# A change to a kernel

A Trainium2 kernel in raw Bass. Each change is traced through the code before it is run; then its result is given, and at the end why.

## The inputs

From the reference program:

~~~python
kernel_name = 'mk_decoder_preln_d1_seqx_r8_05e152'
~~~

The reference program's inputs, by name, type and shape:

~~~text
x: float32 [32, 128, 128]
ctx_1024: float32 [32, 128, 128]
L0_attn_w_qkv: float32 [384, 128]
L0_attn_w_out: float32 [128, 128]
L0_xattn_Wq: float32 [128, 128]
L0_xattn_bq: float32 [128]
L0_xattn_Wk: float32 [128, 128]
L0_xattn_bk: float32 [128]
L0_xattn_Wv: float32 [128, 128]
L0_xattn_bv: float32 [128]
L0_xattn_Wo: float32 [128, 128]
L0_xattn_bo: float32 [128]
L0_ffn_gate_w: float32 [128, 8]
L0_ffn_w1: float32 [8, 128, 512]
L0_ffn_w2: float32 [8, 512, 128]
~~~

## The kernel

This version passes the check below. Parts that the changes do not touch are left out, as marked.

~~~python
import math
import numpy as np
import concourse.bass as bass
from concourse import mybir
P = 128
B = 32
HEADS, HD = 16, 8
BLK = 32
NBLK = P // BLK
G = 4
NG = HEADS // G
WIN = 2 * BLK
PAIRS = HEADS // 2
VC = 2 * HD + 2
SELF_WINDOW, CROSS_WINDOW = 32, 16
SCALE = 1.0 / math.sqrt(HD)
EPS = 1e-5
MASKED = -1e30
E, F, TOPK = 8, 512, 2
FC = F // P
TOKENS = B * P
CAP = TOKENS + P
ROW = P + 4
SLOTS = (TOKENS * TOPK + E * (P - 1)) // P
U = 8
BLOCKS = -(-SLOTS // U) * U
C_IDENT = 0
C_COS = C_IDENT + P
C_SIN = C_COS + 2 * P
C_MASKS = C_SIN + 2 * P
C_HEAD = C_MASKS + 2 * WIN
C_GROUP = C_HEAD + G
C_BEFORE = C_GROUP + NG
C_IOTA = C_BEFORE + P
C_ROWNO = C_IOTA + E
C_REGION = C_ROWNO + 1
C_BLOCKNO = C_REGION + E
C_END = C_BLOCKNO + BLOCKS
KEYS_OF = [(0, None), (0, 1), (2, 1), (2, 3)]
BLOCK_ORDER = (0, 2, 1, 3)
# ... lines 41 to 53 left out
        for slot in range(2):
# ... lines 55 to 73 left out
def build(nc, x_in, ctxT_in, consts_in, wself_in, wcross_in, cols_in, rows_in, gate_in, w1_in, w2_in, out, parts=3):
    from contextlib import ExitStack
    F32, BF16, I32, U32 = mybir.dt.float32, mybir.dt.bfloat16, mybir.dt.int32, mybir.dt.uint32
    ALU, ACT, AX = mybir.AluOpType, mybir.ActivationFunctionType, mybir.AxisListType
    ctx = ExitStack()
    with ctx:
        def sb(name, shape, dt=F32):
            return ctx.enter_context(nc.sbuf_tensor(name, shape, dt))
        def pb(name):
            return ctx.enter_context(nc.psum_tensor(name, [P, 512], F32))
        def sem(name):
            return ctx.enter_context(nc.semaphore(name))
        sent = nc.dram_tensor("sent_rows", [(E + 1) * CAP, ROW], F32, kind="Internal").ap()
        results = nc.dram_tensor("expert_results", [TOPK * TOKENS, P], F32, kind="Internal").ap()
# ... lines 88 to 92 left out
        rows = sb("rows", [P, 2 * P])
# ... lines 94 to 101 left out
        mean_var = sb("mean_var", [P, 2, 2])
# ... lines 103 to 105 left out
        rstd = sb("rstd", [P, 2])
# ... lines 107 to 119 left out
        att = sb("att", [P, P])
        attT = sb("attT", [P, P])
        p_scores = [pb("p_scores0"), pb("p_scores1")]
        p_probsT = [pb("p_probsT0"), pb("p_probsT1")]
        p_qk, p_v, p_att, p_misc = pb("p_qk"), pb("p_v"), pb("p_att"), pb("p_misc")
        p_xT, p_attT, p_proj = p_misc[:, 0:P], p_misc[:, P:2 * P], p_misc[:, 2 * P:3 * P]
        row = sb("row", [P, 2, TOPK, ROW])
        xn3 = sb("xn3", [P, 2, P])
        x3T = sb("x3T", [P, P])
        logits = sb("logits", [P, 2, E])
        top = sb("top", [P, 2, 8])
        top_at = sb("top_at", [P, 2, 8], U32)
        top_atf = sb("top_atf", [P, 2, TOPK])
        ratio = sb("ratio", [P, 2, 1])
        ratio1 = sb("ratio1", [P, 2, 1])
        onehot = sb("onehot", [P, 2 * TOPK, E])
        begin = sb("begin", [P, E])
        place = sb("place", [P, 2 * TOPK, E])
        mine = sb("mine", [P, 2 * TOPK, E])
        slot_f = sb("slot_f", [P, 2 * TOPK])
        slot_u = sb("slot_u", [P, 2, TOPK], U32)
        result_no = sb("result_no", [P, 2, TOPK])
        pad_row = sb("pad_row", [P, ROW])
        pad_f = sb("pad_f", [P, E + 1])
        pad_u = sb("pad_u", [P, E + 1], U32)
        count_i = sb("count_i", [P, E], I32)
        nblocks_i = sb("nblocks_i", [P, E], I32)
# ... lines 147 to 152 left out
        p_x3T = p_qk[:, 3 * P:4 * P]
# ... lines 154 to 161 left out
        CH = 4
# ... lines 163 to 168 left out
        s_ctx = [sem(f"ctx_loaded{i}") for i in range(2)]
        s_stats, s_mv, s_ve, s_rstd = sem("stats_made"), sem("mean_var_made"), sem("var_eps_made"), sem("rstd_made")
        s_xn, s_xTraw, s_xT = sem("xn_made"), sem("xT_in_psum"), sem("xT_made")
        s_bo = sem("bo_added")
# ... lines 173 to 177 left out
        s_attraw, s_inv, s_att = sem("att_in_psum"), sem("sums_inverted"), sem("att_made")
        s_aTraw, s_aT, s_proj, s_res = sem("attT_in_psum"), sem("attT_made"), sem("proj_in_psum"), sem("x_updated")
        s_st3, s_xn3, s_x3Traw, s_x3T = sem("stats3_made"), sem("xn3_made"), sem("x3T_in_psum"), sem("x3T_made")
        s_rows, s_gate, s_ratio = sem("rows_filled"), sem("gate_in_psum"), sem("ratio_made")
        s_choose, s_onehot, s_placed = sem("choosing_steps"), sem("onehot_made"), sem("places_in_psum")
        s_place, s_slot, s_begun = sem("placing_steps"), sem("slots_made"), sem("begin_moved")
        s_sent = [sem(f"rows_sent{i}") for i in range(2)]
        s_pads, s_padsent, s_table, s_tab = sem("pads_made"), sem("pads_sent"), sem("table_steps"), sem("table_made")
        s_got = [sem(f"rows_got{i}") for i in range(U)]
        s_back = [sem(f"results_sent{i}") for i in range(U)]
        s_gTraw, s_gT, s_up, s_gelu = sem("gotT_in_psum"), sem("gotT_made"), sem("hidden_in_psum"), sem("hidden_made")
        s_hTraw, s_hT, s_down, s_y = sem("hiddenT_in_psum"), sem("hiddenT_made"), sem("y_in_psum"), sem("y_weighted")
        s_read = [sem(f"results_read{i}") for i in range(2)]
        s_plain = sem("waits_standing_alone")
        s_sum, s_out = sem("results_added"), sem("out_written")
        block = ctx.enter_context(nc.Block())
        def cv(at, n):
            return consts[:, at:at + n]
        def x_of(n):
            return x[:, bass.ts(n, P)]
        ident = cv(C_IDENT, P)
        def key_step(j):
            first, second = KEYS_OF[j]
            at = BLOCK_ORDER.index(first)
            return at, (NBLK if second is None else BLOCK_ORDER.index(second)) - at
        def pair_of_blocks(tile, j):
            at, step = key_step(j)
            n = tile.ndim if hasattr(tile, "ndim") else 2
            if n == 2:
                v = tile.rearrange("p (b k) -> p b k", k=BLK)
                return v[:, at:at + step + 1:step, :]
            v = tile.rearrange("p h (b k) -> p h b k", k=BLK)
            return v[:, :, at:at + step + 1:step, :]
        FIRST = -4
        SPAN = [(2, B), (8, B + 4)]
        def steps(eng, kind, step):
            loop_from, last = SPAN[kind]
            pairs = (B - 4 - loop_from) // 2
            for c in range(FIRST, loop_from):
                step(0, c)
            with eng.Fori(0, pairs) as h:
                step(h, loop_from)
                step(h, loop_from + 1)
            for c in range(loop_from + 2 * pairs, last + 1):
                step(0, c)
        def runs(h, c, lead):
            return not isinstance(h, int) or 0 <= c + lead < B
        def wait(eng, s, value):
            if not isinstance(value, int) or value > 0:
                eng.wait_ge(s, value)
        def plain(eng):
            eng.sem_inc(s_plain, 1)
        @block.sync
        def _(sp):
# ... lines 232 to 237 left out
            sp.dma_start(cols[:, :], cols_in).then_inc(s_w, 16)
            sp.dma_start(rows[:, :], rows_in.partition_broadcast(P)).then_inc(s_w, 16)
            sp.dma_start(gate[:, :], gate_in).then_inc(s_w, 16)
            for b in (4, 11, 18, 25):
# ... lines 242 to 244 left out
            for slot in range(2):
                sp.dma_start(ctxT[:, slot, :], ctxT_in[slot]).then_inc(s_ctx[slot], 16)
            if parts > 1:
              with sp.Fori(1, B // 2) as h:
                for slot in range(2):
                    sp.wait_ge(s_vraw, 2 * h + (B + slot - 1))
                    sp.dma_start(ctxT[:, slot, :], ctxT_in[bass.ds(2 * h + slot, 1)].rearrange("o p t -> (o p) t")).then_inc(s_ctx[slot], 16)
            if parts > 2:
                for slot in range(U):
                    sp.wait_ge(s_back[slot], 16 * BLOCKS // U)
                rv = results.rearrange("(n s) d -> s n d", s=P)
                ov = out.rearrange("b s d -> s b d")
                def read(t):
                    if t >= 2:
                        sp.wait_ge(s_sum, TOPK * (t - 1))
                    for k in range(TOPK):
                        sp.dma_start(back[:, t % 2, k, :, :], rv[:, k * B + t * CH:k * B + (t + 1) * CH, :]).then_inc(s_read[t % 2], 16)
# ... lines 262 to 272 left out
        def attention(kind):
            base = B * kind
            own = kind == 0
            w = wself if own else wcross
            wq, wqr, wk, wkr, wv, wo = (
                [w[:, i * P:(i + 1) * P] for i in range(6)] if own
                else [w[:, 0:P], None, w[:, P:2 * P], None, w[:, 2 * P:3 * P], w[:, 3 * P:4 * P]])
            def pe_step(h, c):
                def at(lead):
                    return 2 * h + (c + lead)
                def count(lead):
                    return 2 * h + (c + lead + base)
                if runs(h, c, 1):
                    n = count(1)
                    wait(nc.tensor, s_probs, n)
                    for half in range(2):
                        nc.tensor.matmul(p_scores[half][:, :], ident_bf[:, :],
                                         masks_bf[:, kind * WIN:(kind + 1) * WIN].unsqueeze(1).to_broadcast([P, HEADS // 2, WIN]),
                                         start=True, stop=False, skip_group_check=True)
# ... lines 292 to 299 left out
                if runs(h, c, -1):
# ... lines 301 to 304 left out
                    if runs(h, c, 2):
                        nc.tensor.wait_ge(s_xT, count(2) + 1)
                    nc.tensor.transpose(p_attT, att[:, :], ident).then_inc(s_aTraw, 1)
                if runs(h, c, 2):
                    n = count(2)
                    nc.tensor.wait_ge(s_xT, n + 1)
                    wait(nc.tensor, s_qk, n)
                    if not own and runs(h, c, -3):
                        nc.tensor.wait_ge(s_x3T, at(-3) + 1)
                    q_tokens = xnT[:, (c + 2) % 2, :].rearrange("p (lo hi k) -> p hi lo k", lo=2, k=BLK)
                    if own:
                        nc.tensor.matmul(p_qk[:, 0:P], wq, q_tokens, start=True, stop=True)
                        nc.tensor.matmul(p_qk[:, P:2 * P], wk, xnT[:, (c + 2) % 2, :], start=True, stop=True)
                        nc.tensor.matmul(p_qk[:, 2 * P:3 * P], wqr, q_tokens, start=True, stop=True)
                        nc.tensor.matmul(p_qk[:, 3 * P:4 * P], wkr, xnT[:, (c + 2) % 2, :], start=True, stop=True).then_inc(s_qkraw, 1)
                    else:
                        slot = (c + 2) % 2
                        nc.tensor.matmul(p_qk[:, 0:P], wq, q_tokens, start=True, stop=True)
                        nc.tensor.wait_ge(s_ctx[slot], 16 * h + 16 * ((c + 2) // 2 + 1))
                        nc.tensor.matmul(p_qk[:, P:2 * P], wk, ctxT[:, slot, :], start=True, stop=True).then_inc(s_qkraw, 1)
                if runs(h, c, -1):
                    n = count(-1)
                    nc.tensor.wait_ge(s_aT, n + 1)
                    nc.tensor.matmul(p_proj, attT[:, :], wo, start=True, stop=True).then_inc(s_proj, 1)
                if not own:
                    route_pe(h, c)
# ... lines 331 to 346 left out
                if runs(h, c, 3):
# ... lines 348 to 350 left out
                    wait(nc.tensor, s_res, count(0) if runs(h, c, -1) else 0)
                    nc.tensor.transpose(p_xT, xn[:, (c + 3) % 2, :], ident).then_inc(s_xTraw, 1)
                if not own and runs(h, c, -2):
                    n = at(-2)
                    nc.tensor.wait_ge(s_xn3, n + 1)
                    wait(nc.tensor, s_x3T, n)
                    if runs(h, c, 2):
                        nc.tensor.wait_ge(s_qk, count(2) + 1)
                    nc.tensor.transpose(p_x3T, xn3[:, c % 2, :], ident).then_inc(s_x3Traw, 1)
                if runs(h, c, 2):
                    n = count(2)
                    wait(nc.tensor, s_v, n)
                    src = xnT[:, (c + 2) % 2, :] if own else ctxT[:, (c + 2) % 2, :]
                    for t, j in enumerate((1, 2, 3)):
                        at0, step = key_step(j)
# ... lines 366 to 370 left out
                if runs(h, c, 0):
# ... lines 372 to 378 left out
                    for m in range(PAIRS):
                        for j in range(NBLK):
                            mm = nc.tensor.matmul(p_att[j * BLK:(j + 1) * BLK, m * VC:(m + 1) * VC],
                                                  probsT[:, m, j * BLK:(j + 1) * BLK], values[:, slot, j, m, :],
                                                  start=True, stop=True)
                    mm.then_inc(s_attraw, 1)
            def act_step(h, c):
                def count(lead):
                    return 2 * h + (c + lead + base)
                if runs(h, c, -1):
                    n = count(-1)
                    nc.scalar.wait_ge(s_aTraw, n + 1)
                    wait(nc.scalar, s_proj, n)
                    nc.scalar.copy(attT[:, :], p_attT).then_inc(s_aT, 1)
                if not own and runs(h, c, 2):
                    n = count(2)
                    nc.scalar.wait_ge(s_qkraw, n + 1)
                    wait(nc.scalar, s_spread, n)
                    nc.scalar.activation(qk[:, 1, :], p_qk[:, P:2 * P], ACT.Identity, bias=cols[:, 1:2])
                    nc.scalar.activation(qk[:, 0, :], p_qk[:, 0:P], ACT.Identity, bias=cols[:, 0:1]).then_inc(s_qk, 1)
                if runs(h, c, 0):
                    n = count(0)
                    nc.scalar.wait_ge(s_pTraw, n + 1)
                    wait(nc.scalar, s_attraw, n)
                    for half in range(2):
                        a = nc.scalar.copy(probsT[:, 4 * half:4 * half + 4, :],
                                           p_probsT[half][:, :].rearrange("p (m q) -> p m q", q=P))
                    a.then_inc(s_pT, 1)
                if runs(h, c, 1):
                    n = count(1)
                    nc.scalar.wait_ge(s_shifted, n + 1)
                    wait(nc.scalar, s_pTraw, n)
                    for half in range(2):
                        a = nc.scalar.activation(probs[:, half * 512:half * 512 + 512], p_scores[half][:, :], ACT.Exp, scale=SCALE)
                    a.then_inc(s_probs, 1)
                if runs(h, c, 3):
                    n = count(3)
                    nc.scalar.wait_ge(s_xTraw, n + 1)
                    wait(nc.scalar, s_vraw, n - 1)
                    nc.scalar.copy(xnT[:, (c + 3) % 2, :].rearrange("p (lo hi k) -> p lo hi k", lo=2, k=BLK),
                                   p_xT.rearrange("p (hi lo k) -> p lo hi k", lo=2, k=BLK)).then_inc(s_xT, 1)
                if not own:
                    fill_rows(h, c)
                    route_act(h, c)
                    ratio_act(h, c)
            def pool_step(h, c):
                def count(lead):
                    return 2 * h + (c + lead + base)
                if runs(h, c, 4) or (not own and runs(h, c, -2)):
                    n = count(4)
                    both = 1 if own else 2
                    nc.gpsimd.wait_ge(s_mv, n + 1)
                    if runs(h, c, 3):
                        wait(nc.gpsimd, s_xn, n)
                    if not own and runs(h, c, -3):
                        nc.gpsimd.wait_ge(s_xn3, 2 * h + (c - 2))
                    nc.gpsimd.tensor_tensor(var_eps[:, 0:both], mean_var[:, 0:both, 1:2].squeeze(2) if both == 1 else mean_var[:, :, 1],
                                            eps[:, 0:1].to_broadcast([P, both]), ALU.add).then_inc(s_ve, 1)
                    nc.gpsimd.wait_ge(s_ve, n + 1)
                    nc.gpsimd.tensor_tensor(rstd[:, 0:both], var_eps[:, 0:both], minus_half[:, 0:1].to_broadcast([P, both]), ALU.pow).then_inc(s_rstd, 1)
                if runs(h, c, 2):
                    n = count(2)
                    nc.gpsimd.wait_ge(s_qk, n + 1)
                    wait(nc.gpsimd, s_scores, n)
                    nc.gpsimd.tensor_tensor(k_heads[:, :, 0:P], qk[:, 1:2, :].to_broadcast([P, G, P]),
                                            cv(C_HEAD, G).unsqueeze(2).to_broadcast([P, G, P]), ALU.mult)
                    nc.gpsimd.tensor_tensor(q_groups[:, :, :], qk[:, 0:1, :].to_broadcast([P, NG, P]),
                                            cv(C_GROUP, NG).unsqueeze(2).to_broadcast([P, NG, P]), ALU.mult).then_inc(s_spread, 1)
                if not own and runs(h, c, 4):
                    nc.gpsimd.wait_ge(s_xn, count(4) + 1)
                    nc.gpsimd.tensor_tensor(x_of(2 * h + (c + 4)), x_of(2 * h + (c + 4)), rows[:, P:2 * P], ALU.add).then_inc(s_bo, 1)
                if not own:
                    route_pool(h, c)
            def dve_step(h, c):
                def at(lead):
                    return 2 * h + (c + lead)
                def count(lead):
                    return 2 * h + (c + lead + base)
                norm_now, norm3_now = runs(h, c, 4), not own and runs(h, c, -2)
                if norm_now or norm3_now:
                    n = count(4)
                    wait(nc.vector, s_rstd, n)
                    if norm_now:
                        plain(nc.vector)
                        nc.vector.bn_stats(stats[:, 0, :], x_of(at(4))).then_inc(s_stats, 1)
                    if norm3_now:
                        nc.vector.wait_ge(s_res, count(-2) + 1)
                        plain(nc.vector)
                        nc.vector.bn_stats(stats[:, 1, :], x_of(at(-2))).then_inc(s_st3, 1)
                    if norm_now:
                        nc.vector.wait_ge(s_stats, n + 1)
                        plain(nc.vector)
                        a = nc.vector.bn_aggr(mean_var[:, 0, :], stats[:, 0, :])
                    if norm3_now:
                        nc.vector.wait_ge(s_st3, at(-2) + 1)
                        plain(nc.vector)
                        a = nc.vector.bn_aggr(mean_var[:, 1, :], stats[:, 1, :])
# ... lines 476 to 484 left out
                if runs(h, c, -1):
                    n = count(-1)
                    nc.vector.wait_ge(s_proj, n + 1)
                    if not own:
                        nc.vector.wait_ge(s_bo, n - base + 1)
                    nc.vector.tensor_tensor(x_of(at(-1)), x_of(at(-1)), p_proj, ALU.add).then_inc(s_res, 1)
                if own and runs(h, c, 2):
                    n = count(2)
                    nc.vector.wait_ge(s_qkraw, n + 1)
                    wait(nc.vector, s_spread, n)
                    if True:
                        pq = p_qk[:, :].rearrange("p (t f k) -> p t f k", t=2, f=2)
                        nc.vector.tensor_tensor(turned_cos[:, :, :], pq[:, 0], cv(C_COS, 2 * P).rearrange("p (f k) -> p f k", f=2), ALU.mult)
                        nc.vector.tensor_tensor(turned_sin[:, :, :], pq[:, 1], cv(C_SIN, 2 * P).rearrange("p (f k) -> p f k", f=2), ALU.mult).then_inc(s_rot, 1)
                        nc.vector.wait_ge(s_rot, n + 1)
                        nc.vector.tensor_tensor(qk[:, :, :], turned_cos[:, :, :], turned_sin[:, :, :], ALU.add).then_inc(s_qk, 1)
                if norm_now or norm3_now:
                    n = count(4)
                    nc.vector.wait_ge(s_rstd, n + 1)
                    nc.vector.wait_ge(s_mv, n + 1)
                    if norm3_now:
                        wait(nc.vector, s_rows, at(-2) - 1)
                        a = nc.vector.tensor_scalar(xn3[:, c % 2, :], x_of(at(-2)), mean_var[:, 1, 0:1], rstd[:, 1:2],
                                                    ALU.subtract, ALU.mult).then_inc(s_xn3, 1)
                    if norm_now:
                        wait(nc.vector, s_xTraw, n - 1)
                        a = nc.vector.tensor_scalar(xn[:, c % 2, :], x_of(at(4)), mean_var[:, 0, 0:1], rstd[:, 0:1],
                                                    ALU.subtract, ALU.mult).then_inc(s_xn, 1)
                if not own:
                    route_dve_bank(h, c)
                if runs(h, c, 0):
                    n = count(0)
                    nc.vector.wait_ge(s_attraw, n + 1)
                    pairs = p_att[:, 0:PAIRS * VC].rearrange("p (m v) -> p m v", v=VC)
                    nc.vector.reciprocal(inv_sum[:, :, :], pairs[:, :, 2 * HD:VC]).then_inc(s_inv, 1)
                    nc.vector.wait_ge(s_inv, n + 1)
                    wait(nc.vector, s_aTraw, n)
                    nc.vector.tensor_tensor(att[:, :].rearrange("p (m t d) -> p m t d", t=2, d=HD),
                                            pairs[:, :, 0:2 * HD].rearrange("p m (t d) -> p m t d", t=2),
                                            inv_sum[:, :, :].unsqueeze(3).to_broadcast([P, PAIRS, 2, HD]), ALU.mult).then_inc(s_att, 1)
                if runs(h, c, 2):
                    n = count(2)
# ... lines 527 to 546 left out
            return pe_step, act_step, pool_step, dve_step
        def n_is_first(n):
            return isinstance(n, int) and n == 0
        CHOOSE_STEPS, PLACE_STEPS = 6, 8
        def choosing(h, c):
            if c % 2 == 0 and runs(h, c, -4):
                return True, h + (c - 4) // 2
            return False, None
        def placing(h, c):
            if c % 2 == 1 and runs(h, c, -5):
                return True, h + (c - 5) // 2
            return False, None
        def route_pe(h, c):
            n = 2 * h + (c - 3)
            if runs(h, c, -3):
                nc.tensor.wait_ge(s_x3T, n + 1)
                if c % 2 == 0:
                    wait(nc.tensor, s_begun, h + (c - 4) // 2)
                else:
                    wait(nc.tensor, s_choose, CHOOSE_STEPS * (h + (c - 5) // 2) + 1)
                t = (c - 3) % 2
                nc.tensor.matmul(p_logits[:, t * E:(t + 1) * E], x3T[:, :], gate[:, :], start=True, stop=True).then_inc(s_gate, 1)
            now, pair = placing(h, c)
            if now:
                nc.tensor.wait_ge(s_onehot, pair + 1)
                for g in range(2 * TOPK):
                    for before in range(g + 1):
                        nc.tensor.matmul(p_place[:, g * E:(g + 1) * E], cv(C_BEFORE, P) if before == g else ones[:, :], onehot[:, before, :],
                                         start=(before == 0), stop=(before == g))
                for g in range(2 * TOPK):
                    mm = nc.tensor.matmul(p_total, ones[:, :], onehot[:, g, :], start=(g == 0), stop=(g == 2 * TOPK - 1))
                mm.then_inc(s_placed, 1)
        def route_bank(eng, h, c):
            now, pair = choosing(h, c)
            if now:
                eng.wait_ge(s_choose, CHOOSE_STEPS * pair + 1)
            now, pair = placing(h, c)
            if now:
                eng.wait_ge(s_begun, pair + 1)
        def route_act(h, c):
            if runs(h, c, -2):
                n = 2 * h + (c - 2)
                nc.scalar.wait_ge(s_x3Traw, n + 1)
                wait(nc.scalar, s_gate, n)
                nc.scalar.copy(x3T[:, :], p_x3T).then_inc(s_x3T, 1)
        def fill_rows(h, c):
            if runs(h, c, -4):
                n = 2 * h + (c - 4)
                t = c % 2
                if not isinstance(h, int) or c - 4 >= 2:
                    nc.scalar.wait_ge(s_sent[t], 32 * h + 32 * ((c - 4) // 2))
                nc.scalar.wait_ge(s_xn3, n + 1)
                nc.scalar.copy(row[:, t, :, 0:P], xn3[:, t:t + 1, :].to_broadcast([P, TOPK, P])).then_inc(s_rows, 1)
        def ratio_act(h, c):
            now, pair = choosing(h, c)
            if now:
                nc.scalar.wait_ge(s_choose, CHOOSE_STEPS * pair + 3)
                wait(nc.scalar, s_place, PLACE_STEPS * pair - PLACE_STEPS + 4)
                for t in range(2):
                    a = nc.scalar.activation(ratio[:, t, :], top[:, t, 0:1], ACT.Exp, bias=top[:, t, 1:2], scale=-1.0)
                a.then_inc(s_ratio, 1)
        def route_pool(h, c):
            if runs(h, c, -5):
                t = (c - 5) % 2
                nc.gpsimd.wait_ge(s_slot, h + (c - 5) // 2 + 1)
                nc.gpsimd.wait_ge(s_rows, 2 * h + (c - 5) + 1)
                plain(nc.gpsimd)
                for k in range(TOPK):
                    nc.gpsimd.indirect_dma_start(out=sent, out_offset=bass.IndirectOffsetOnAxis(ap=slot_u[:, t, k:k + 1], axis=0),
                                                 in_=row[:, t, k, :], in_offset=None).then_inc(s_sent[t], 16)
        def route_dve_bank(h, c):
            V = nc.vector
            now, pair = choosing(h, c)
            if now:
                V.wait_ge(s_gate, 2 * pair + 2)
                V.tensor_copy(logits[:, :, :], p_logits.rearrange("p (t e) -> p t e", t=2)).then_inc(s_choose, 1)
            now, pair = placing(h, c)
            if now:
                V.wait_ge(s_placed, pair + 1)
                wait(V, s_begun, pair)
                V.tensor_tensor(place[:, :, :], begin[:, :].unsqueeze(1).to_broadcast([P, 2 * TOPK, E]),
                                p_place.rearrange("p (g e) -> p g e", e=E), ALU.add).then_inc(s_place, 1)
                V.wait_ge(s_place, PLACE_STEPS * pair + 1)
                V.tensor_tensor(begin[:, :], begin[:, :], p_total, ALU.add).then_inc(s_begun, 1)
        def route_dve(h, c):
            V = nc.vector
            now, pair = choosing(h, c)
            if now:
                def done(op):
                    op.then_inc(s_choose, 1)
                def needs(j):
                    V.wait_ge(s_choose, CHOOSE_STEPS * pair + j)
                needs(1)
                wait(V, s_ratio, pair)
# ... lines 641 to 655 left out
            if now:
                def done(op):
                    op.then_inc(s_place, 1)
                def needs(j):
                    V.wait_ge(s_place, PLACE_STEPS * pair + j)
                V.wait_ge(s_ratio, pair + 1)
                done(V.tensor_scalar(ratio1[:, :, :], ratio[:, :, :], 1.0, None, ALU.add))
                if not isinstance(h, int) or c - 5 >= 2:
                    for t in range(2):
                        V.wait_ge(s_sent[t], 32 * h + 32 * ((c - 5) // 2))
                needs(2)
                done(V.reciprocal(row[:, :, 0, P:P + 1], ratio1[:, :, :]))
                needs(3)
                done(V.tensor_tensor(row[:, :, 1, P:P + 1], row[:, :, 0, P:P + 1], ratio[:, :, :], ALU.mult))
                needs(1)
                V.wait_ge(s_onehot, pair + 1)
                done(V.tensor_tensor(mine[:, :, :], place[:, :, :], onehot[:, :, :], ALU.mult))
                done(V.tensor_copy(row[:, :, :, P + 1:P + 2].squeeze(3), result_no[:, :, :]))
                needs(5)
                done(V.tensor_reduce(slot_f[:, :], mine[:, :, :], AX.X, ALU.add))
                needs(6)
                done(V.tensor_scalar(result_no[:, :, :], result_no[:, :, :], float(2 * P), None, ALU.add))
                needs(8)
                V.tensor_copy(slot_u[:, :, :].rearrange("p t k -> p (t k)"), slot_f[:, :]).then_inc(s_slot, 1)
        def route_table():
            V = nc.vector
            count = [0]
            def chain(op):
                op.then_inc(s_table, 1)
                count[0] += 1
                V.wait_ge(s_table, count[0])
            taken = begin[:, :]
            V.wait_ge(s_begun, B // 2)
            chain(V.tensor_scalar(pad_f[:, 0:E], taken, consts[:, C_ROWNO:C_ROWNO + 1], None, ALU.add))
            chain(V.tensor_scalar(pad_f[:, E:E + 1], consts[:, C_ROWNO:C_ROWNO + 1], float(E * CAP), None, ALU.add))
            V.tensor_copy(pad_u[:, :], pad_f[:, :]).then_inc(s_pads, 1)
            chain(V.tensor_tensor(nblocks[:, :], taken, cv(C_REGION, E), ALU.subtract))
            chain(V.tensor_scalar(count_i[:, :], nblocks[:, :], float(P - 1), None, ALU.add))
            chain(V.tensor_scalar(nblocks_i[:, :], count_i[:, :], 7, None, ALU.arith_shift_right))
            chain(V.tensor_copy(ends[:, 0, :], nblocks_i[:, :]))
            for s_, step in enumerate((1, 2, 4)):
                V.tensor_copy(ends[:, s_ + 1, 0:step], ends[:, s_, 0:step])
                chain(V.tensor_tensor(ends[:, s_ + 1, step:E], ends[:, s_, step:E], ends[:, s_, 0:E - step], ALU.add))
            chain(V.tensor_scalar(skip[:, :], ends[:, 0, :], -float(P), float(CAP), ALU.mult, ALU.add))
            number = cv(C_BLOCKNO, BLOCKS)
            chain(V.tensor_tensor(past[:, :, :], number.unsqueeze(2).to_broadcast([P, BLOCKS, E]),
                                  ends[:, 3:4, :].to_broadcast([P, BLOCKS, E]), ALU.is_ge))
            chain(V.tensor_reduce(block_f[:, 0, :], past[:, :, :], AX.X, ALU.add))
            chain(V.tensor_scalar(block_f[:, 0, :], block_f[:, 0, :], float(E - 1), float(F), ALU.min, ALU.mult))
            chain(V.tensor_tensor(past[:, :, :], past[:, :, :], skip[:, :].unsqueeze(1).to_broadcast([P, BLOCKS, E]), ALU.mult))
            chain(V.tensor_reduce(block_f[:, 1, :], past[:, :, :], AX.X, ALU.add))
            chain(V.scalar_tensor_tensor(out=block_f[:, 1, :], in0=number, scalar=float(P), in1=block_f[:, 1, :], op0=ALU.mult, op1=ALU.add))
            chain(V.tensor_scalar(block_f[:, 1, :], block_f[:, 1, :], float(E * CAP), None, ALU.min))
            V.tensor_copy(block_tab[:, :, :], block_f[:, :, :]).then_inc(s_tab, 1)
        LEAD = 4
        def expert_steps(eng, step):
            loop_from = U + 1
            turns = (BLOCKS - LEAD - loop_from) // U
            cols = {}
            for c in range(-2, loop_from):
                step(0, c, cols)
            with eng.Fori(0, turns) as h:
                cols = {}
                for c in range(loop_from, loop_from + U):
                    step(h, c, cols)
            cols = {}
            for c in range(loop_from + U * turns, BLOCKS + 1):
                step(0, c, cols)
        def block_there(h, c, lead):
            return not isinstance(h, int) or 0 <= c + lead < BLOCKS
        def table_at(which, i):
            return block_tab[0:1, which, bass.ds(i, 1)]
        def expert_pe(h, c, cols):
            n = U * h + c
            def col(lead):
                if c + lead not in cols:
                    cols[c + lead] = nc.tensor.value_load(table_at(0, n + lead), min_val=0, max_val=(E - 1) * F)
                return cols[c + lead]
            if block_there(h, c, 0):
                at = col(0)
                nc.tensor.wait_ge(s_gT, n + 1)
                wait(nc.tensor, s_gelu, n)
                nc.tensor.matmul(p_hidden[:, :], gotT[:, :], w1[:, bass.ds(at, F)], start=True, stop=True).then_inc(s_up, 1)
            if block_there(h, c, 1) and (not isinstance(h, int) or c >= 0) and c != 2 * U:
                col(1)
# ... lines 741 to 747 left out
            if block_there(h, c, 1):
                nc.tensor.wait_ge(s_got[(c + 1) % U], 16 * h + 16 * ((c + 1) // U + 1))
                wait(nc.tensor, s_gT, n + 1)
                nc.tensor.transpose(p_gotT, got[:, (c + 1) % U, 0:P], ident).then_inc(s_gTraw, 1)
            if block_there(h, c, 0):
                nc.tensor.wait_ge(s_gelu, n + 1)
# ... lines 754 to 756 left out
                mm.then_inc(s_hTraw, 1)
        def read_rows(h, c, lead, n):
            slot = (c + lead) % U
            if not isinstance(h, int) or c + lead >= U:
                nc.scalar.wait_ge(s_y, n + lead + 1 - U)
            first = nc.scalar.value_load(table_at(1, n + lead), min_val=0, max_val=E * CAP)
            nc.scalar.dma_start(got[:, slot, :], sent[bass.ds(first, P), :]).then_inc(s_got[slot], 16)
        def expert_act(h, c, _):
            n = U * h + c
# ... lines 766 to 778 left out
        def expert_dve(h, c, _):
            n = U * h + c
            if block_there(h, c, -1):
                slot = (c - 1) % U
                nc.vector.wait_ge(s_down, n)
                if not isinstance(h, int) or c - 1 >= U:
                    nc.vector.wait_ge(s_back[slot], 16 * h + 16 * ((c - 1) // U))
                nc.vector.wait_ge(s_got[slot], 16 * h + 16 * ((c - 1) // U + 1))
                nc.vector.tensor_copy(result_at[:, slot:slot + 1], got[:, slot, P + 1:P + 2])
                nc.vector.tensor_scalar(weighted[:, slot, :], p_y, got[:, slot, P:P + 1], None, ALU.mult).then_inc(s_y, 1)
            if block_there(h, c, 0):
                nc.vector.wait_ge(s_hTraw, n + 1)
                wait(nc.vector, s_down, n)
                nc.vector.tensor_copy(hiddenT[:, :, :], p_hiddenT[:, :].rearrange("p (f t) -> p f t", t=P)).then_inc(s_hT, 1)
        def expert_pool(h, c, _):
            n = U * h + c
            if block_there(h, c, -1):
                slot = (c - 1) % U
                nc.gpsimd.wait_ge(s_y, n)
                plain(nc.gpsimd)
                nc.gpsimd.indirect_dma_start(out=results, out_offset=bass.IndirectOffsetOnAxis(ap=result_at[:, slot:slot + 1], axis=0),
                                             in_=weighted[:, slot, :], in_offset=None,
                                             bounds_check=TOPK * TOKENS - 1, oob_is_err=False).then_inc(s_back[slot], 16)
        kinds = [attention(0), attention(1)]
        @block.tensor
        def _(pe):
            pe.wait_ge(s_w, 16 * 6)
            pe.wait_ge(s_const, 6)
            pe.wait_ge(s_zero, 4)
            for k in range(min(parts, 2)):
                steps(pe, k, kinds[k][0])
            if parts > 2:
                pe.wait_ge(s_slot, B // 2)
                pe.wait_ge(s_moe_w, 32)
                pe.wait_ge(s_tab, 1)
                expert_steps(pe, expert_pe)
        @block.scalar
        def _(act):
            for k in range(min(parts, 2)):
                steps(act, k, kinds[k][1])
            if parts > 2:
                act.wait_ge(s_tab, 1)
                for slot in range(2):
                    act.wait_ge(s_sent[slot], 16 * TOPK * B // 2)
                act.wait_ge(s_padsent, 16 * (E + 1))
                expert_steps(act, expert_act)
        @block.gpsimd
        def _(pool):
            nc.gpsimd.memset(k_heads[:, :, :], 0.0).then_inc(s_zero, 1)
            pool.wait_ge(s_w, 16 * 6)
            pool.wait_ge(s_const, 6)
# ... lines 830 to 839 left out
        def _(dve):
            dve.wait_ge(s_w, 16 * 6)
            nc.vector.tensor_copy(ident_bf[:, :], ident).then_inc(s_const, 1)
            nc.vector.tensor_scalar(minus_ident_bf[:, :], ident, -1.0, None, ALU.mult).then_inc(s_const, 1)
            nc.vector.tensor_copy(masks_bf[:, :], cv(C_MASKS, 2 * WIN)).then_inc(s_const, 1)
            nc.vector.memset(eps[:, :], EPS).then_inc(s_const, 1)
# ... lines 846 to 857 left out
            for t in range(2):
                for k in range(TOPK):
                    nc.vector.tensor_scalar(result_no[:, t, k:k + 1], rowno, float(k * TOKENS + t * P), None, ALU.add).then_inc(s_const, 1)
            dve.wait_ge(s_pads, 1)
            nc.vector.tensor_scalar(pad_row[:, P + 1:P + 2], rowno, float(TOPK * TOKENS), None, ALU.add).then_inc(s_const, 1)
            dve.wait_ge(s_const, 12)
            dve.wait_ge(s_x[0], 16)
# ... lines 865 to 867 left out
            if parts > 2:
                route_table()
                expert_steps(dve, expert_dve)
                for t in range(B // CH):
                    dve.wait_ge(s_read[t % 2], 32 * (t // 2 + 1))
                    for k in range(TOPK):
                        part = x[:, t * CH * P:(t + 1) * CH * P].rearrange("p (b d) -> p b d", d=P)
                        if k:
                            dve.wait_ge(s_sum, TOPK * t + k)
                        nc.vector.tensor_tensor(part, part, back[:, t % 2, k, :, :], ALU.add).then_inc(s_sum, 1)
def laid_out(i):
    f = lambda a: np.asarray(a)
    qkv, wo = f(i["L0_attn_w_qkv"]), f(i["L0_attn_w_out"])
    half = np.arange(P).reshape(HEADS, 2, HD // 2)[:, ::-1].reshape(-1)
# ... lines 882 to 896 left out
def kernel(**inputs):
    import concourse.bacc as _bacc
    from concourse.bass_utils import run_bass_kernel_spmd as _run
    nc = _bacc.Bacc("TRN2", target_bir_lowering=False, num_devices=1)
    arrays = laid_out(inputs)
    args = [nc.dram_tensor(n, a.shape, mybir.dt.from_np(a.dtype), kind="ExternalInput").ap() for n, a in arrays.items()]
    out = nc.dram_tensor("out", (B, P, P), mybir.dt.float32, kind="ExternalOutput").ap()
    build(nc, *args, out)
    r = _run(nc, [arrays], core_ids=[0])
    return r.results[0]["out"]
~~~

## The check

Each version is built for the chip and then run in the instruction-level simulator with its race detector on. The run must end, and the outputs must be finite and agree with the reference within bounds. A version can fail by a data race, a semaphore race, a deadlock, NaN or inf, wrong values, a read of memory that it has not written, or a refusal by the build. The simulator fills memory that was never written with NaN and refuses most reads of bytes that still belong to an earlier tile.

## Change 1, to the kernel above

~~~diff
--- before.py
+++ after.py
@@ -123,8 +123,8 @@
         p_probsT = [pb("p_probsT0"), pb("p_probsT1")]
         p_qk, p_v, p_att, p_misc = pb("p_qk"), pb("p_v"), pb("p_att"), pb("p_misc")
         p_xT, p_attT, p_proj = p_misc[:, 0:P], p_misc[:, P:2 * P], p_misc[:, 2 * P:3 * P]
-        row = sb("row", [P, 2, TOPK, ROW])
-        xn3 = sb("xn3", [P, 2, P])
+        row = sb("row", [P, 4, TOPK, ROW])
+        xn3 = sb("xn3", [P, 4, P])
         x3T = sb("x3T", [P, P])
         logits = sb("logits", [P, 2, E])
         top = sb("top", [P, 2, 8])
@@ -137,7 +137,7 @@
         place = sb("place", [P, 2 * TOPK, E])
         mine = sb("mine", [P, 2 * TOPK, E])
         slot_f = sb("slot_f", [P, 2 * TOPK])
-        slot_u = sb("slot_u", [P, 2, TOPK], U32)
+        slot_u = sb("slot_u", [P, 4, TOPK], U32)
         result_no = sb("result_no", [P, 2, TOPK])
         pad_row = sb("pad_row", [P, ROW])
         pad_f = sb("pad_f", [P, E + 1])
@@ -181,7 +181,7 @@
         s_rows, s_gate, s_ratio = sem("rows_filled"), sem("gate_in_psum"), sem("ratio_made")
         s_choose, s_onehot, s_placed = sem("choosing_steps"), sem("onehot_made"), sem("places_in_psum")
         s_place, s_slot, s_begun = sem("placing_steps"), sem("slots_made"), sem("begin_moved")
-        s_sent = [sem(f"rows_sent{i}") for i in range(2)]
+        s_sent = [sem(f"rows_sent{i}") for i in range(4)]
         s_pads, s_padsent, s_table, s_tab = sem("pads_made"), sem("pads_sent"), sem("table_steps"), sem("table_made")
         s_got = [sem(f"rows_got{i}") for i in range(U)]
         s_back = [sem(f"results_sent{i}") for i in range(U)]
@@ -209,16 +209,17 @@
             v = tile.rearrange("p h (b k) -> p h b k", k=BLK)
             return v[:, :, at:at + step + 1:step, :]
         FIRST = -4
-        SPAN = [(2, B), (8, B + 4)]
+        TURN = 4
+        SPAN = [(2, B), (8, B + 5)]
         def steps(eng, kind, step):
             loop_from, last = SPAN[kind]
-            pairs = (B - 4 - loop_from) // 2
+            turns = (B - 4 - loop_from) // TURN
             for c in range(FIRST, loop_from):
                 step(0, c)
-            with eng.Fori(0, pairs) as h:
-                step(h, loop_from)
-                step(h, loop_from + 1)
-            for c in range(loop_from + 2 * pairs, last + 1):
+            with eng.Fori(0, turns) as h:
+                for c in range(loop_from, loop_from + TURN):
+                    step(h, c)
+            for c in range(loop_from + TURN * turns, last + 1):
                 step(0, c)
         def runs(h, c, lead):
             return not isinstance(h, int) or 0 <= c + lead < B
@@ -279,9 +280,9 @@
                 else [w[:, 0:P], None, w[:, P:2 * P], None, w[:, 2 * P:3 * P], w[:, 3 * P:4 * P]])
             def pe_step(h, c):
                 def at(lead):
-                    return 2 * h + (c + lead)
+                    return TURN * h + (c + lead)
                 def count(lead):
-                    return 2 * h + (c + lead + base)
+                    return TURN * h + (c + lead + base)
                 if runs(h, c, 1):
                     n = count(1)
                     wait(nc.tensor, s_probs, n)
@@ -320,7 +321,7 @@
                     else:
                         slot = (c + 2) % 2
                         nc.tensor.matmul(p_qk[:, 0:P], wq, q_tokens, start=True, stop=True)
-                        nc.tensor.wait_ge(s_ctx[slot], 16 * h + 16 * ((c + 2) // 2 + 1))
+                        nc.tensor.wait_ge(s_ctx[slot], 8 * TURN * h + 16 * ((c + 2) // 2 + 1))
                         nc.tensor.matmul(p_qk[:, P:2 * P], wk, ctxT[:, slot, :], start=True, stop=True).then_inc(s_qkraw, 1)
                 if runs(h, c, -1):
                     n = count(-1)
@@ -356,7 +357,7 @@
                     wait(nc.tensor, s_x3T, n)
                     if runs(h, c, 2):
                         nc.tensor.wait_ge(s_qk, count(2) + 1)
-                    nc.tensor.transpose(p_x3T, xn3[:, c % 2, :], ident).then_inc(s_x3Traw, 1)
+                    nc.tensor.transpose(p_x3T, xn3[:, (c - 2) % 4, :], ident).then_inc(s_x3Traw, 1)
                 if runs(h, c, 2):
                     n = count(2)
                     wait(nc.tensor, s_v, n)
@@ -384,7 +385,7 @@
                     mm.then_inc(s_attraw, 1)
             def act_step(h, c):
                 def count(lead):
-                    return 2 * h + (c + lead + base)
+                    return TURN * h + (c + lead + base)
                 if runs(h, c, -1):
                     n = count(-1)
                     nc.scalar.wait_ge(s_aTraw, n + 1)
@@ -423,7 +424,7 @@
                     ratio_act(h, c)
             def pool_step(h, c):
                 def count(lead):
-                    return 2 * h + (c + lead + base)
+                    return TURN * h + (c + lead + base)
                 if runs(h, c, 4) or (not own and runs(h, c, -2)):
                     n = count(4)
                     both = 1 if own else 2
@@ -431,11 +432,13 @@
                     if runs(h, c, 3):
                         wait(nc.gpsimd, s_xn, n)
                     if not own and runs(h, c, -3):
-                        nc.gpsimd.wait_ge(s_xn3, 2 * h + (c - 2))
+                        nc.gpsimd.wait_ge(s_xn3, TURN * h + (c - 2))
                     nc.gpsimd.tensor_tensor(var_eps[:, 0:both], mean_var[:, 0:both, 1:2].squeeze(2) if both == 1 else mean_var[:, :, 1],
                                             eps[:, 0:1].to_broadcast([P, both]), ALU.add).then_inc(s_ve, 1)
                     nc.gpsimd.wait_ge(s_ve, n + 1)
                     nc.gpsimd.tensor_tensor(rstd[:, 0:both], var_eps[:, 0:both], minus_half[:, 0:1].to_broadcast([P, both]), ALU.pow).then_inc(s_rstd, 1)
+                if not own:
+                    route_pool(h, c)
                 if runs(h, c, 2):
                     n = count(2)
                     nc.gpsimd.wait_ge(s_qk, n + 1)
@@ -446,14 +449,12 @@
                                             cv(C_GROUP, NG).unsqueeze(2).to_broadcast([P, NG, P]), ALU.mult).then_inc(s_spread, 1)
                 if not own and runs(h, c, 4):
                     nc.gpsimd.wait_ge(s_xn, count(4) + 1)
-                    nc.gpsimd.tensor_tensor(x_of(2 * h + (c + 4)), x_of(2 * h + (c + 4)), rows[:, P:2 * P], ALU.add).then_inc(s_bo, 1)
-                if not own:
-                    route_pool(h, c)
+                    nc.gpsimd.tensor_tensor(x_of(TURN * h + (c + 4)), x_of(TURN * h + (c + 4)), rows[:, P:2 * P], ALU.add).then_inc(s_bo, 1)
             def dve_step(h, c):
                 def at(lead):
-                    return 2 * h + (c + lead)
+                    return TURN * h + (c + lead)
                 def count(lead):
-                    return 2 * h + (c + lead + base)
+                    return TURN * h + (c + lead + base)
                 norm_now, norm3_now = runs(h, c, 4), not own and runs(h, c, -2)
                 if norm_now or norm3_now:
                     n = count(4)
@@ -502,14 +503,14 @@
                     n = count(4)
                     nc.vector.wait_ge(s_rstd, n + 1)
                     nc.vector.wait_ge(s_mv, n + 1)
-                    if norm3_now:
-                        wait(nc.vector, s_rows, at(-2) - 1)
-                        a = nc.vector.tensor_scalar(xn3[:, c % 2, :], x_of(at(-2)), mean_var[:, 1, 0:1], rstd[:, 1:2],
-                                                    ALU.subtract, ALU.mult).then_inc(s_xn3, 1)
                     if norm_now:
                         wait(nc.vector, s_xTraw, n - 1)
                         a = nc.vector.tensor_scalar(xn[:, c % 2, :], x_of(at(4)), mean_var[:, 0, 0:1], rstd[:, 0:1],
                                                     ALU.subtract, ALU.mult).then_inc(s_xn, 1)
+                    if norm3_now:
+                        wait(nc.vector, s_rows, at(-2) - 3)
+                        a = nc.vector.tensor_scalar(xn3[:, (c - 2) % 4, :], x_of(at(-2)), mean_var[:, 1, 0:1], rstd[:, 1:2],
+                                                    ALU.subtract, ALU.mult).then_inc(s_xn3, 1)
                 if not own:
                     route_dve_bank(h, c)
                 if runs(h, c, 0):
@@ -550,20 +551,20 @@
         CHOOSE_STEPS, PLACE_STEPS = 6, 8
         def choosing(h, c):
             if c % 2 == 0 and runs(h, c, -4):
-                return True, h + (c - 4) // 2
+                return True, TURN // 2 * h + (c - 4) // 2
             return False, None
         def placing(h, c):
             if c % 2 == 1 and runs(h, c, -5):
-                return True, h + (c - 5) // 2
+                return True, TURN // 2 * h + (c - 5) // 2
             return False, None
         def route_pe(h, c):
-            n = 2 * h + (c - 3)
+            n = TURN * h + (c - 3)
             if runs(h, c, -3):
                 nc.tensor.wait_ge(s_x3T, n + 1)
                 if c % 2 == 0:
-                    wait(nc.tensor, s_begun, h + (c - 4) // 2)
+                    wait(nc.tensor, s_begun, TURN // 2 * h + (c - 4) // 2)
                 else:
-                    wait(nc.tensor, s_choose, CHOOSE_STEPS * (h + (c - 5) // 2) + 1)
+                    wait(nc.tensor, s_choose, CHOOSE_STEPS * (TURN // 2 * h + (c - 5) // 2) + 1)
                 t = (c - 3) % 2
                 nc.tensor.matmul(p_logits[:, t * E:(t + 1) * E], x3T[:, :], gate[:, :], start=True, stop=True).then_inc(s_gate, 1)
             now, pair = placing(h, c)
@@ -585,16 +586,16 @@
                 eng.wait_ge(s_begun, pair + 1)
         def route_act(h, c):
             if runs(h, c, -2):
-                n = 2 * h + (c - 2)
+                n = TURN * h + (c - 2)
                 nc.scalar.wait_ge(s_x3Traw, n + 1)
                 wait(nc.scalar, s_gate, n)
                 nc.scalar.copy(x3T[:, :], p_x3T).then_inc(s_x3T, 1)
         def fill_rows(h, c):
             if runs(h, c, -4):
-                n = 2 * h + (c - 4)
-                t = c % 2
-                if not isinstance(h, int) or c - 4 >= 2:
-                    nc.scalar.wait_ge(s_sent[t], 32 * h + 32 * ((c - 4) // 2))
+                n = TURN * h + (c - 4)
+                t = c % 4
+                if not isinstance(h, int) or c - 4 >= 4:
+                    nc.scalar.wait_ge(s_sent[t], 32 * h + 32 * ((c - 4) // 4))
                 nc.scalar.wait_ge(s_xn3, n + 1)
                 nc.scalar.copy(row[:, t, :, 0:P], xn3[:, t:t + 1, :].to_broadcast([P, TOPK, P])).then_inc(s_rows, 1)
         def ratio_act(h, c):
@@ -606,10 +607,10 @@
                     a = nc.scalar.activation(ratio[:, t, :], top[:, t, 0:1], ACT.Exp, bias=top[:, t, 1:2], scale=-1.0)
                 a.then_inc(s_ratio, 1)
         def route_pool(h, c):
-            if runs(h, c, -5):
-                t = (c - 5) % 2
-                nc.gpsimd.wait_ge(s_slot, h + (c - 5) // 2 + 1)
-                nc.gpsimd.wait_ge(s_rows, 2 * h + (c - 5) + 1)
+            if runs(h, c, -6):
+                t = (c - 6) % 4
+                nc.gpsimd.wait_ge(s_slot, TURN // 2 * h + (c - 6) // 2 + 1)
+                nc.gpsimd.wait_ge(s_rows, TURN * h + (c - 6) + 1)
                 plain(nc.gpsimd)
                 for k in range(TOPK):
                     nc.gpsimd.indirect_dma_start(out=sent, out_offset=bass.IndirectOffsetOnAxis(ap=slot_u[:, t, k:k + 1], axis=0),
@@ -660,23 +661,24 @@
                     V.wait_ge(s_place, PLACE_STEPS * pair + j)
                 V.wait_ge(s_ratio, pair + 1)
                 done(V.tensor_scalar(ratio1[:, :, :], ratio[:, :, :], 1.0, None, ALU.add))
-                if not isinstance(h, int) or c - 5 >= 2:
-                    for t in range(2):
-                        V.wait_ge(s_sent[t], 32 * h + 32 * ((c - 5) // 2))
+                half = slice((c - 5) % 4, (c - 5) % 4 + 2)
+                if not isinstance(h, int) or c - 5 >= 4:
+                    for t in range(half.start, half.stop):
+                        V.wait_ge(s_sent[t], 32 * h + 32 * ((c - 5) // 4))
                 needs(2)
-                done(V.reciprocal(row[:, :, 0, P:P + 1], ratio1[:, :, :]))
+                done(V.reciprocal(row[:, half, 0, P:P + 1], ratio1[:, :, :]))
                 needs(3)
-                done(V.tensor_tensor(row[:, :, 1, P:P + 1], row[:, :, 0, P:P + 1], ratio[:, :, :], ALU.mult))
+                done(V.tensor_tensor(row[:, half, 1, P:P + 1], row[:, half, 0, P:P + 1], ratio[:, :, :], ALU.mult))
                 needs(1)
                 V.wait_ge(s_onehot, pair + 1)
                 done(V.tensor_tensor(mine[:, :, :], place[:, :, :], onehot[:, :, :], ALU.mult))
-                done(V.tensor_copy(row[:, :, :, P + 1:P + 2].squeeze(3), result_no[:, :, :]))
+                done(V.tensor_copy(row[:, half, :, P + 1:P + 2].squeeze(3), result_no[:, :, :]))
                 needs(5)
                 done(V.tensor_reduce(slot_f[:, :], mine[:, :, :], AX.X, ALU.add))
                 needs(6)
                 done(V.tensor_scalar(result_no[:, :, :], result_no[:, :, :], float(2 * P), None, ALU.add))
                 needs(8)
-                V.tensor_copy(slot_u[:, :, :].rearrange("p t k -> p (t k)"), slot_f[:, :]).then_inc(s_slot, 1)
+                V.tensor_copy(slot_u[:, half, :].rearrange("p t k -> p (t k)"), slot_f[:, :]).then_inc(s_slot, 1)
         def route_table():
             V = nc.vector
             count = [0]
~~~

### Trace

1. Hunks in order.
- `row`, `xn3`: 2 to 4 slots. `slot_u`: 2 to 4 slots.
- `s_sent`: 2 to 4 semaphores.
- `TURN = 4`; second span ends at `B + 5`; `steps` unrolls four steps per turn.
- `pe_step`: `at`, `count`, the `s_ctx` value, the `xn3` slot of the transpose to `p_x3T`.
- `act_step`, `pool_step`, `dve_step`: `TURN * h`; `route_pool` moves ahead of the `k_heads` block; the `xn` and `xn3` writes swap; the `s_rows` wait loosens from `- 1` to `- 3`.
- `choosing`, `placing`, `route_pe`, `route_act`: counts rescaled.
- `fill_rows`: slot `c % 4`, with `s_sent` values per four items.
- `route_pool`: lead -5 to -6, slot `(c - 6) % 4`.
- `route_dve`: writes go to `half`, with waits on two of the four `s_sent`.

2. Loop bounds. Kind 0: loop_from 2, turns = 26 // 4 = 6, so the loop covers 2..25 and the tail 26..32. Kind 1: loop_from 8, turns = 20 // 4 = 5, so 8..27, then 28..37. The greatest index in the kind 1 loop is 27 + 4 = 31 and the least is 8 - 6 = 2, so treating every lead as present inside the loop is right. In kind 0 the loop's greatest is 25 + 4 = 29. Slots taken from `c % 4` or `c % 2` hold in each turn, because one turn advances by 4.

3. Context loads. Item c + 2 needs 16 * ((c + 2) // 2 + 1) on its slot. One turn has two items per slot, so 32h, and `8 * TURN * h` is 32h. At c = 8, h = 1 (item 14) it gives 32 + 96 = 128, and item 14 is the eighth of slot 0: 16 * 8 = 128. Agreed.

4. `xn3` slots. The vector engine writes item c-2 in slot (c-2) % 4, the transpose reads the same slot, and `fill_rows` for item c-4 reads c % 4, which equals (c-4) % 4. Is the overwrite of item c-6 ordered? `wait(nc.vector, s_rows, at(-2) - 3)` is c-5, so items 0..c-6 are copied. The transpose reader of item c-6 is older: ScalarE waited `s_x3Traw` for that item in `route_act` of step c-4, before `fill_rows` of step c-2. Both readers are covered.

5. Swap of `xn` and `xn3`. Could GpSimd overwrite `rstd` while the later `xn3` operation still reads it? At step c+1 it waits `s_xn3 >= TURN * h + (c + 1 - 2)`, that is c-1, which counts item c-2. The `x_of` addition waits `s_xn` for its own item. Closed by those waits.

6. `row` and `slot_u` reuse. `fill_rows` of item n = c-4 waits 32 * (n // 4) on `s_sent[n % 4]`. For item 4 (c = 8, h = 0) that is 32, two scatters of item 0. For item 8 (h = 1) it is 64. The scatter of item n-4 is issued by GpSimd at step n+2, before step n+4, so there is no cycle here. The placing step c = 5 uses half 0:2, c = 7 uses 2:4, c = 9 uses 0:2 with waits of 32 on semaphores 0 and 1. The slices stay within 4 and `slot_u[:, half, :]` is contiguous for its rearrange. The writes of P and P+1 columns and of `slot_u` all follow these waits. The full multiple of 16 per DMA is what marks all data landed, as the Trainium skill's DMA page says, and both scatters of an item are counted before the next item on that semaphore is issued.

7. `route_pool` moved. At c = 6 it handles item 0 and waits `s_slot >= 1`, raised by the vector engine in step 5; `s_rows >= 1` comes from ScalarE in step 4. At c = 7: item 1, `s_slot >= 0 + 1`, fine. At c = 37: item 31, `s_slot >= 25 // 2 + ...` is miswritten here; the right figure comes next.

8. Correction: (37 - 6) // 2 + 1 = 16, and 16 pairs exist, the last at c = 35. `s_rows >= 32` is reached at step 35. So every scatter is issued within the longer span, and the waits of the moved block depend only on earlier steps. In the loop, c = 8: `2h + 2` for item 4h + 2, pair 2h + 1, agreed.

9. Pair counts. `TURN // 2 * h` is 2h pairs per turn. Choosing at c = 8 is pair 2h + 2, at c = 10 pair 2h + 3; placing at c = 9 is 2h + 2. `route_pe` at c = 8 waits `s_begun >= 2h + 2`, raised by placing at steps up to c = 7, closed.

10. Other users of `s_sent`. Which lines still assume two semaphores? In `@block.scalar`: `for slot in range(2): act.wait_ge(s_sent[slot], 16 * TOPK * B // 2)`. The value is 16 * 2 * 32 // 2 = 512. The diff does not touch it. The increments: `indirect_dma_start(...).then_inc(s_sent[t], 16)` with `t = (c - 6) % 4`. Items with t = 0 are 0, 4, ..., 28: eight items, two scatters each, 8 * 2 * 16 = 256. `s_sent[0]` therefore ends at 256, likewise 1, 2 and 3. In the old code t = (c - 5) % 2 gave 16 items and 512, so the wait matched.

11. Could something else raise it? The pad scatters are waited through `s_padsent` with 16 * (E + 1), a separate semaphore. No other printed line increments `s_sent`, and the left-out lines of the GpSimd block are unchanged from a version in which 512 was exactly the total from the items.

12. What follows. ScalarE stops before `expert_steps(act, expert_act)`, so no `read_rows` runs and `s_got` stays 0. TensorE waits `s_got[0] >= 16` at its first block. The vector engine then waits on the expert semaphores, GpSimd on `s_y`, and the sync engine on `s_back[slot]`. Nothing in that chain releases ScalarE.

13. Space. `row` grows by 2 * 2 * 132 * 4 = 2112 B, `xn3` by 1024 B, `slot_u` by 16 B per partition. The growth is small and the total cannot be formed, since several allocations are left out. Two more semaphores are added.

14. Weighing. The four-slot rotation, the rescaled counts and the moved blocks close on their printed waits, so no race is found in the attention steps. The stale wait for 512 against a final 256 is certain on every schedule and is met after the second attention pass. Parts of `dve_step` and `route_dve` are left out, and nothing is claimed about them. The forecast is a hang.

Verdict before the run: it deadlocks (chance of passing: 2 in 100).

### Result

The version deadlocked.

~~~text
DeadlockException: Deadlock detected!
simulate(): machine quiescent with 8 timeline(s) still parked — deadlock:
  The program has branches, so an instruction said to be still to come may never run.
  Core 0: ACT is stuck at I-5181 (EventSemaphore, just before kernel.py:764): rows_sent0 (Sem148) is 256 and must be >= 512. Everything found on this core that adds to it has run; PL I-6300 (DMACopy, kernel.py:616) is the last in program order.
  Core 0: PL is stuck at I-6357 (EventSemaphore, just before kernel.py:801): y_weighted (Sem179) is 0 and must be >= 1. DVE I-8110 (TensorScalarPtr, kernel.py:790) would add 1, but comes 3 instructions after I-8106, where DVE is stuck; 23 more instructions would add to it.
  Core 0: PE is stuck at I-3190 (Matmult, kernel.py:753): rows_got0 (Sem156) is 0 and must be >= 16. ACT I-5195 (DMACopy, kernel.py:765) would add 16, but comes 5 instructions after I-5181, where ACT is stuck; 2 more instructions would add to it.
  Core 0: SP is stuck at I-98 (EventSemaphore, just after kernel.py:252): results_sent0 (Sem164) is 0 and must be >= 144. PL I-6360 (DMACopy, kernel.py:801) would add 16, but comes 2 instructions after I-6357, where PL is stuck; 2 more instructions would add to it.
  Core 0: DVE is stuck at I-8106 (TensorCopy, kernel.py:794): hiddenT_in_psum (Sem176) is 0 and must be >= 1. PE I-3222 (Matmult, kernel.py:758) would add 1, but comes 14 instructions after I-3190, where PE is stuck; 23 more instructions would add to it.
~~~

## Trying a fix

Step 10 found this fault. The message has ACT holding at `rows_sent0`, 256 against 512, in the `@block.scalar` wait; PL, PE, SP and DVE wait behind it. A repair can count 256 on each of the four semaphores, keeping every scatter covered before `read_rows`.

~~~diff
--- before.py
+++ after.py
@@ -821,6 +821,6 @@
             if parts > 2:
                 act.wait_ge(s_tab, 1)
-                for slot in range(2):
-                    act.wait_ge(s_sent[slot], 16 * TOPK * B // 2)
+                for slot in range(4):
+                    act.wait_ge(s_sent[slot], 16 * TOPK * B // 4)
                 act.wait_ge(s_padsent, 16 * (E + 1))
                 expert_steps(act, expert_act)
~~~

Each semaphore receives eight items times two scatters times 16, which is 256, and the new value is 16 * 2 * 32 // 4 = 256. All 64 row scatters are then complete before ScalarE reads `sent`. The expert phase had not run before, so it could reveal a hidden fault, such as a left-out fill of `row` that still covers two slots. The printed expert code has no other dependence on the slot count, so a pass is likely. Chance of passing: 90 in 100.

The patched version passed the check.

The pass confirms that the four waits on 256 can be met and that the expert phase then completes; the patched version was not run on a chip. The patch cures the fault: all 64 row scatters are still awaited before `read_rows`. It gives up no overlap and no part of the change. The possible left-out fill of `row` was named only as a risk. No run tested alone the moved `route_pool` or the swapped `xn` and `xn3` writes.

## Why change 1 failed

The rule comes from the code: a `wait_ge` passes only if the program holds enough increments for it. Before the change the drain was protected by a match, because the loop's index and the final wait both divided the items over two semaphores.

A wait for 256 on the first two semaphores alone would end the hang but leave the final counts of `s_sent[2]` and `s_sent[3]` unawaited: in `fill_rows` ScalarE has waited for 224 on `s_sent[2]` and `s_sent[3]`, which by itself counts only the earlier items.

A chip would hang too, though that is not run: the count can never be met, and the Trainium skill's page on debugging hangs names unsatisfiable semaphore waits as a usual cause.

The trace in hindsight. The forecast before the run was right, and step 10 decided it. Step 12's chain matches the message for TensorE, GpSimd, SP and DVE.

Step 7 is false in "`s_slot >= 25 // 2 + ...`": for c = 37 the value is (37 - 6) // 2 + 1 = 16, as step 8 then states.

Step 11 leaned on left-out GpSimd lines to exclude further increments; "Everything found on this core that adds to it has run" settles that doubt. The closures of steps 4 to 9 are supported by the patched version, which passes with those lines unchanged from the failing one. No second fault showed.

To carry over. When work is spread over more semaphores, recompute every wait on that family, including final drains outside the edited loop: both the number of semaphores covered and the total that each one can reach.
